# A change to a kernel

A Trainium2 kernel in raw Bass. Each change is traced through the code before it is run; then its result is given, and at the end why.

## The inputs

From the reference program:

~~~python
kernel_name = 'mk_adj_resnorm_d2_adj_r2_6adcec'
_drawn_inputs = setup_inputs
def setup_inputs(seed: int=0):
    np.random.seed(seed)
    _w = jnp.asarray
    def _rec_inputs():
        import jax
        import jax.numpy as jnp
        _gk = jax.random.key(seed)
        x = -0.0002928 + 1 * jax.random.normal(jax.random.fold_in(_gk, 1), (8192, 128), jnp.float32)
        _a = jax.random.bernoulli(jax.random.fold_in(_gk, 2), 0.000488281, (8192, 8192))
        _a = jnp.logical_or(_a, jnp.eye(8192, dtype=bool))
        _af = _a.astype(jnp.float32)
        _af = _af * jax.random.uniform(jax.random.fold_in(_gk, 3), (8192, 8192), jnp.float32, 0.05, 6.10351e-05)
        adj = _af
        return (x, adj)
    x, adj = _rec_inputs()
    def _L0_gnn_setup():
        import jax, jax.numpy as jnp
        import numpy as np
        N_NODES = 8192
        D_FEAT = 128
        key = jax.random.key(seed)
        k1, k2, k3, k4 = jax.random.split(key, 4)
        X = jax.random.normal(k1, (N_NODES, D_FEAT), dtype=jnp.float32)
        A_hat = jax.random.uniform(k2, (N_NODES, N_NODES), dtype=jnp.float32) / N_NODES
        w = jax.random.uniform(k3, (N_NODES,), dtype=jnp.float32)
        W_agg = jax.random.normal(k4, (D_FEAT, D_FEAT), dtype=jnp.float32) / np.sqrt(D_FEAT)
        return {'X': X, 'A_hat': A_hat, 'w': w, 'W_agg': W_agg}
    _L0_gnn_all = _L0_gnn_setup()
    _L0_gnn_in = {k: v for k, v in _L0_gnn_all.items() if k in ('w', 'W_agg')}
    del _L0_gnn_all
    def _L1_gnn_setup():
        import jax, jax.numpy as jnp
        import numpy as np
        N = 8192
        F_IN = 128
        F_OUT = 128
        EPS = 0.0001
        key = jax.random.key(seed)
        k1, k2, k3 = jax.random.split(key, 3)
        features = jax.random.normal(k1, (N, F_IN), dtype=jnp.float32)
        adj = jax.random.uniform(k2, (N, N), dtype=jnp.float32)
        limit = float(np.sqrt(6.0 / (F_IN + F_OUT)))
        weight = jax.random.uniform(k3, (F_IN, F_OUT), dtype=jnp.float32, minval=-limit, maxval=limit)
        return {'features': features, 'adj': adj, 'weight': weight}
    _L1_gnn_all = _L1_gnn_setup()
    _L1_gnn_in = {k: v for k, v in _L1_gnn_all.items() if k in ('weight',)}
    del _L1_gnn_all
    return {'x': x, 'adj': adj, 'L0_gnn_w': _L0_gnn_in['w'], 'L0_gnn_W_agg': _L0_gnn_in['W_agg'], 'L1_gnn_weight': _L1_gnn_in['weight']}
def setup_inputs(seed=0):
    import zlib
    import numpy as np
    out = dict(_drawn_inputs(seed))
    spreads = {}
    factors = {}
    for name, (base, spread) in spreads.items():
        noise = np.random.default_rng([zlib.crc32(name.encode()), seed]).standard_normal(out[name].shape)
        drawn = base * np.exp(spread * noise) if base else spread * noise
        out[name] = jnp.asarray(drawn.astype(out[name].dtype))
    for name, factor in factors.items():
        out[name] = (out[name] * factor).astype(out[name].dtype)
    return out
~~~

## The kernel

This version passes the check below. Lines that stand in the diff are not repeated here, as marked.

~~~python
import numpy as np
import concourse.bass as bass
from concourse import mybir
from contextlib import ExitStack
F32 = mybir.dt.float32
F32R = mybir.dt.float32r
ALU = mybir.AluOpType
ACT = mybir.ActivationFunctionType
AX = mybir.AxisListType
P = 128
N = 8192
D = 128
# ... lines 13 to 37 stand in the diff
        def ps(name, shape):
            return ctx.enter_context(nc.psum_tensor(name, shape, F32))
        def sem(name):
            return ctx.enter_context(nc.semaphore(name))
        x_hi = sb("x_hi", [P, KT, D], F32R)
        x_lo = sb("x_lo", [P, KT, D], F32R)
# ... lines 44 to 52 stand in the diff
        w1 = sb("w1", [P, D])
        w1_row = sb("w1_row", [P, D])
        w_in = sb("w_in", [KT, P])
        exp_w = sb("exp_w", [P, KT])
        gate = sb("gate", [P, SUB + KT])
        keep = sb("keep", [P, KT])
        minus_half = sb("minus_half", [P, SUB])
        x_in = sb("x_in", [P, 2, XT, D])
        agg = sb("agg", [P, ROWS])
        part_out = sb("part_out", [P, ROWS])
        part_in = sb("part_in", [P, ROWS])
        act_out = sb("act_out", [P, SUB, D])
        inv_sum = sb("inv_sum", [P, SUB])
        v = sb("v", [P, SUB, D])
        sq = sb("sq", [P, SUB, D])
        fold = sb("fold", [P, SUB, D // 2])
        y = sb("y", [P, SUB, D])
# ... lines 70 to 86 stand in the diff
        weights_loaded = sem("weights_loaded")
        ident_ready = sem("ident_ready")
        zeros_ready = sem("zeros_ready")
        w_turned = sem("w_turned")
        exp_done = sem("exp_done")
        gate_step = sem("gate_step")
        pool_step = sem("pool_step")
        agg_ready = sem("agg_ready")
        part_ready = sem("part_ready")
        part_stored = sem("part_stored")
        part_loaded = sem("part_loaded")
# ... lines 98 to 103 stand in the diff
            return r * NSB + (NSB - 1) - c
        def at2(a, b, second, c):
            if second:
                return start2(a, b, True) + (NSB - 1 - c)
            return a * (2 * (NSB + 1) - 1) + b * (NSB + 1) + c + n_pass1
        def start2(a, b, second):
            if second:
# ... lines 111 to 196 stand in the diff
                    for c in reversed(range(NSB)):
                        n = at1(r, c)
                        if c == NSB - 2:
                            pe.wait_ge(exp_done, 1)
                            pe.wait_ge(part_ready, r)
                            nc.tensor.matmul(acc_z[:, :], zeros[:, 0:P], zeros[:, :],
                                             start=True, stop=True)
                        pe.wait_ge(x_ready, NSB - c)
# ... lines 205 to 277 stand in the diff
                                                scale=gate[:, bass.ds(nxt * SUB + s, 1)])
                last.then_inc(act_done, 1)
# ... lines 280 to 286 stand in the diff
                last.then_inc(act_done, 1)
# ... lines 288 to 325 stand in the diff
        def _(dve):
            nc.vector.memset(zeros[:, :].bitcast(F32), 0.0).then_inc(zeros_ready, 1)
            dve.wait_ge(exp_done, 1)
            nc.vector.tensor_scalar(exp_w[:, :], exp_w[:, :], 1.0, None, ALU.add).then_inc(gate_step, 1)
            dve.wait_ge(gate_step, 1)
            nc.vector.reciprocal(gate[:, SUB:], exp_w[:, :]).then_inc(gate_step, 1)
# ... lines 332 to 363 stand in the diff
            def inverse(n2):
# ... lines 365 to 393 stand in the diff
        def _(pool):
            g = nc.gpsimd
            g.memset(ident[:, :], 0.0).then_inc(pool_step, 1)
            pool.wait_ge(pool_step, 1)
# ... lines 398 to 418 stand in the diff
            pool.wait_ge(pool_step, NSB + 3)
            def wide(ap):
                return ap.unsqueeze(2).to_broadcast([P, SUB, D])
            def row_sum(step, dst, src):
                half = D // 2
                step(g.tensor_tensor(fold[:, :, 0:half], src[:, :, 0:half], src[:, :, half:D], ALU.add))
                while half > 2:
                    half //= 2
                    step(g.tensor_tensor(fold[:, :, 0:half], fold[:, :, 0:half],
                                         fold[:, :, half:2 * half], ALU.add))
                step(g.tensor_tensor(dst, fold[:, :, 0], fold[:, :, 1], ALU.add))
            def norm(step, dst):
                row_sum(step, mean[:, :], v)
                step(g.tensor_scalar(mean[:, :], mean[:, :], 1.0 / D, None, ALU.mult))
                step(g.tensor_tensor(v[:, :, :], v[:, :, :], wide(mean[:, :]), ALU.subtract))
                step(g.tensor_tensor(sq[:, :, :], v[:, :, :], v[:, :, :], ALU.mult))
                row_sum(step, var[:, :], sq)
                step(g.tensor_scalar(var[:, :], var[:, :], 1.0 / D, LN_EPS, ALU.mult, ALU.add))
                step(g.tensor_tensor(rstd[:, :], var[:, :], minus_half[:, :], ALU.pow))
                return g.tensor_tensor(dst, v[:, :, :], wide(rstd[:, :]), ALU.mult)
            def counter():
                pool.sem_clear(pool_step)
                count = [0]
                def step(ins):
                    count[0] += 1
                    ins.then_inc(pool_step, 1)
                    pool.wait_ge(pool_step, count[0])
                return step, count
            with pool.Fori(0, NROW) as r:
                step, count = counter()
                tiles = bass.ds(r * SUB, SUB)
                pool.wait_ge(part_ready, r + 1)
                pool.dma_start(partial[r], part_out[:, :]).then_inc(part_stored, 16)
                step(g.tensor_tensor(v[:, :, :], x_hi[:, tiles, :].bitcast(F32),
                                     x_lo[:, tiles, :].bitcast(F32), ALU.add))
# ... lines 454 to 459 stand in the diff
                step(g.tensor_copy(z_hi[:, tiles, :], y[:, :, :]))
                pool.wait_ge(part_stored, r * 16 + 16)
                g.tensor_tensor(z_lo[:, tiles, :], y[:, :, :], z_hi[:, tiles, :].bitcast(F32),
# ... lines 463 to 472 stand in the diff
                        step(g.tensor_tensor(v[:, :, :], z_hi[:, tiles, :].bitcast(F32),
                                             z_lo[:, tiles, :].bitcast(F32), ALU.add))
                        pool.dma_start(part_in[:, :], partial[r]).then_inc(part_loaded, 16)
# ... lines 476 to 487 stand in the diff
    from concourse.bass_utils import run_bass_kernel_spmd
    nc = bacc.Bacc("TRN2", target_bir_lowering=False, num_devices=1)
    arrays, args = {}, []
    for name in _INS:
        a = np.ascontiguousarray(inputs[name])
        arrays[name] = a
        args.append(nc.dram_tensor(name, a.shape, mybir.dt.from_np(a.dtype), kind="ExternalInput").ap())
    out = nc.dram_tensor("y_out", (N, D), F32, kind="ExternalOutput").ap()
    build(nc, *args, out)
    return run_bass_kernel_spmd(nc, [arrays], core_ids=[0]).results[0]["y_out"]
~~~

## The check

Each version is built for the chip and then run in the instruction-level simulator with its race detector on. The run must end, and the outputs must be finite and agree with the reference within bounds. A version can fail by a data race, a semaphore race, a deadlock, NaN or inf, wrong values, a read of memory that it has not written, or a refusal by the build. The simulator fills memory that was never written with NaN and refuses most reads of bytes that still belong to an earlier tile.

## Change 1, to the kernel above

~~~diff
--- before.py
+++ after.py
@@ -13,25 +13,30 @@
 ROWS = 512
 SUB = ROWS // P
 NROW = N // ROWS
-KU = 2
-UCOLS = KU * P
-NU = 4
-SCOLS = NU * UCOLS
+TILES = 4
+Q = P // 4
+HALF = ROWS // 2
+GROUPS = HALF // Q
+LCOLS = 2 * P
+SCOLS = 2 * ROWS
 NSB = N // SCOLS
 KT = N // P
-RB = SCOLS // ROWS
-XT = 8
-TSLOTS = 2
+XT = SCOLS // P
+PSLOTS = 2
 LN_EPS = 1e-5
 OUT_EPS = 1e-4
 def build(nc, x, adj, w, w_agg, weight, out):
     assert NROW * ROWS == N and NSB * SCOLS == N and SCOLS == 2 * ROWS and NROW % 4 == 0
     n_pass1 = NROW * NSB
     partial = nc.dram_tensor("partial", (NROW, P, ROWS), F32, kind="Internal").ap()
-    a_units = adj.rearrange("(r s p) (c k) -> r c p s k", s=SUB, p=P, k=UCOLS)
-    x_tiles = x.rearrange("(t p) d -> p t d", p=P)
-    out_tiles = out.rearrange("(r s p) d -> r p s d", s=SUB, p=P)
-    w_rows = w.rearrange("(t p) -> t p", p=P)
+    a_p = adj.rearrange("(r s p) (c k) -> r c p s k", s=SUB, p=P, k=LCOLS)
+    a_d = adj.rearrange("(r g i) (q k) -> r q i g k", g=GROUPS, i=Q, k=P)
+    x_rows = x.rearrange("(r t p) d -> r p t d", t=TILES, p=P)
+    x_quarter = x.rearrange("(r q t i) d -> r q i t d", q=4, t=TILES, i=Q)
+    out_rows = out.rearrange("(r t p) d -> r p t d", t=TILES, p=P)
+    out_quarter = out.rearrange("(r q t i) d -> r q i t d", q=4, t=TILES, i=Q)
+    w_rows = w.rearrange("(r t p) -> t r p", t=TILES, p=P)
+    w_quarter = w.rearrange("(r q t i) -> t r q i", q=4, t=TILES, i=Q)
     with ExitStack() as ctx:
         def sb(name, shape, dt=F32):
             return ctx.enter_context(nc.sbuf_tensor(name, shape, dt))
@@ -44,9 +49,10 @@
         z_hi = sb("z_hi", [P, KT, D], F32R)
         z_lo = sb("z_lo", [P, KT, D], F32R)
         x1_last = sb("x1_last", [P, KT])
-        raw = sb("raw", [P, NU, SUB, UCOLS])
-        a_hi = sb("a_hi", [P, NU, KU, ROWS], F32R)
-        a_lo = sb("a_lo", [P, NU, KU, ROWS], F32R)
+        raw_p = sb("raw_p", [P, 2, SUB, LCOLS])
+        raw_d = sb("raw_d", [P, 2, GROUPS, P])
+        a_hi = sb("a_hi", [P, 2 * TILES, ROWS], F32R)
+        a_lo = sb("a_lo", [P, 2 * TILES, ROWS], F32R)
         ident = sb("ident", [P, P])
         zeros = sb("zeros", [P, ROWS], F32R)
         w0 = sb("w0", [P, D])
@@ -70,17 +76,23 @@
         mean = sb("mean", [P, SUB])
         var = sb("var", [P, SUB])
         rstd = sb("rstd", [P, SUB])
-        turned = ps("turned", [P, TSLOTS, KU, ROWS])
+        turned_p = ps("turned_p", [P, PSLOTS, ROWS])
+        turned_d = ps("turned_d", [P, TILES, HALF])
         acc = ps("acc", [P, 2, ROWS])
         acc_z = ps("acc_z", [P, ROWS])
         sums = acc_z[:, 0:SUB]
         w_cols = acc_z[:, 0:KT]
         dense = ps("dense", [P, SUB, D])
-        raw_loaded = [sem(f"raw_loaded{u}") for u in range(NU)]
-        turn_done = sem("turn_done")
-        hi_done = sem("hi_done")
-        lo_done = sem("lo_done")
-        mul_done = sem("mul_done")
+        p_loaded = [sem(f"p_loaded{v}") for v in range(2)]
+        d_loaded = [sem(f"d_loaded{h}") for h in range(2)]
+        p_turned = sem("p_turned")
+        p_hi = sem("p_hi")
+        p_lo = sem("p_lo")
+        p_mul = sem("p_mul")
+        d_turned = sem("d_turned")
+        d_hi = sem("d_hi")
+        d_lo = sem("d_lo")
+        d_mul = sem("d_mul")
         x_loaded = [sem(f"x_loaded{b}") for b in range(2)]
         x_ready = sem("x_ready")
         w_loaded = sem("w_loaded")
@@ -98,6 +110,7 @@
         dense_done = sem("dense_done")
         inv_done = sem("inv_done")
         act_done = sem("act_done")
+        act_read = sem("act_read")
         row_out = sem("row_out")
         y_stored = sem("y_stored")
         def at1(r, c):
@@ -111,86 +124,109 @@
                 return a * (2 * (NSB + 1) - 1) + b * (NSB + 1) + (n_pass1 + NSB)
             return a * (2 * (NSB + 1)) + b * (NSB + 1) + n_pass1
         def multiplied_before(n):
-            return n * NU + NU
+            return n * 2 + 2
         block = ctx.enter_context(nc.Block())
         @block.sync
         def _(sp):
             def load(n, r, c):
-                for u in range(NU):
-                    sp.wait_ge(turn_done, n * NU + (u + 1))
-                    sp.dma_start(raw[:, u], a_units[r, c * NU + u]).then_inc(raw_loaded[u], 16)
+                for h in range(2):
+                    sp.wait_ge(d_turned, n * 2 + (h + 1))
+                    for q in range(4):
+                        sp.dma_start(raw_d[q * Q:(q + 1) * Q, h], a_d[r * 2 + h, c * XT + q]
+                                     ).then_inc(d_loaded[h], 16)
+                    sp.wait_ge(p_turned, n * TILES + 2 * (h + 1))
+                    sp.dma_start(raw_p[:, h], a_p[r, c * (XT // 2) + (2 + h)]
+                                 ).then_inc(p_loaded[h], 16)
             with sp.Fori(0, NROW) as r:
                 with sp.Fori(0, NSB) as k:
                     load(r * NSB + k, r, k * -1 + (NSB - 1))
             with sp.Fori(0, NROW // 4) as a:
-                with sp.Fori(0, 2) as b:
+                for b in range(2):
                     with sp.Fori(a, NSB) as c:
                         load(at2(a, b, False, c), a * 2 + b, c)
                     with sp.Fori(0, a + 1) as j:
-                        load(start2(a, b, True) + j, a * -2 + b * -1 + (NROW - 1),
-                             j * -1 + (NSB - 1))
+                        load(start2(a, b, True) + j, a * -2 + (NROW - 1 - b), j * -1 + (NSB - 1))
         @block.tensor
         def _(pe):
-            def turn(n, u):
-                slot = u % TSLOTS
-                pe.wait_ge(raw_loaded[u], n * 16 + 16)
-                for kk in range(KU):
-                    for s in range(SUB):
-                        last = nc.tensor.transpose(turned[:, slot, kk, s * P:(s + 1) * P],
-                                                   raw[:, u, s, kk * P:(kk + 1) * P], ident[:, :])
-                last.then_inc(turn_done, 1)
-            def product(dst, left, right, start=False, stop=False):
-                return nc.tensor.matmul(dst, left, right, start=start, stop=stop,
+            def turn(n, j):
+                pe.wait_ge(p_loaded[j // 2], n * 16 + 16)
+                for s in range(SUB):
+                    last = nc.tensor.transpose(
+                        turned_p[:, j % PSLOTS, s * P:(s + 1) * P],
+                        raw_p[:, j // 2, s, (j % 2) * P:(j % 2 + 1) * P], ident[:, :])
+                last.then_inc(p_turned, 1)
+            def product(dst, left, right, start=False):
+                return nc.tensor.matmul(dst, left, right, start=start, stop=False,
                                         skip_group_check=True)
-            def turn_ahead(n, u):
-                pe.wait_ge(lo_done, n * NU + (u + 1))
-                ahead = u + TSLOTS
-                turn(n + ahead // NU, ahead % NU)
-            def multiply(n, u, c, dst, hi, lo, start, stop, z_too=None, ahead_if=None):
-                tiles = [(c * NU + u) * KU + kk for kk in range(KU)]
-                pe.wait_ge(hi_done, n * NU + (u + 1))
-                for kk, t in enumerate(tiles):
-                    product(dst, lo[:, t, :], a_hi[:, u, kk, :], start=start and kk == 0)
-                    product(dst, hi[:, t, :], a_hi[:, u, kk, :])
+            def three(dst, hi, lo, t, at, start=False):
+                product(dst, lo[:, t, :], a_hi[at], start=start)
+                product(dst, hi[:, t, :], a_hi[at])
+                return product(dst, hi[:, t, :], a_lo[at])
+            def multiply_p(n, j, c, dst, hi, lo, start, z_too=None, ahead_if=None):
+                t, at = c * XT + TILES + j, (slice(None), TILES + j, slice(None))
+                pe.wait_ge(p_hi, n * TILES + (j + 1))
+                product(dst, lo[:, t, :], a_hi[at], start=start)
+                product(dst, hi[:, t, :], a_hi[at])
+                pe.wait_ge(p_lo, n * TILES + (j + 1))
+                ahead = j + PSLOTS
                 if ahead_if is None:
-                    turn_ahead(n, u)
+                    turn(n + ahead // TILES, ahead % TILES)
                 else:
-                    pe.wait_ge(lo_done, n * NU + (u + 1))
                     with pe.If(ahead_if):
-                        turn_ahead(n, u)
+                        turn(n + ahead // TILES, ahead % TILES)
                 if z_too is not None:
                     with pe.If(z_too):
-                        for kk, t in enumerate(tiles):
-                            product(acc_z[:, :], z_lo[:, t, :], a_hi[:, u, kk, :])
-                            product(acc_z[:, :], z_hi[:, t, :], a_hi[:, u, kk, :])
-                            product(acc_z[:, :], z_hi[:, t, :], a_lo[:, u, kk, :])
-                for kk, t in enumerate(tiles):
-                    last = product(dst, hi[:, t, :], a_lo[:, u, kk, :], stop=stop and kk == KU - 1)
-                last.then_inc(mul_done, 1)
-            def dense_layer(count, weights):
+                        three(acc_z[:, :], z_hi, z_lo, t, at)
+                product(dst, hi[:, t, :], a_lo[at]).then_inc(p_mul, 1)
+            def multiply_d(n, h, c, dst, hi, lo, z_too=None):
+                rows = slice(h * HALF, (h + 1) * HALF)
+                pe.wait_ge(d_lo, n * 2 + (h + 1))
+                if z_too is not None:
+                    with pe.If(z_too):
+                        for t in range(TILES):
+                            three(acc_z[:, rows], z_hi, z_lo, c * XT + t, (slice(None), t, rows))
+                for t in range(TILES):
+                    last = three(dst[:, rows], hi, lo, c * XT + t, (slice(None), t, rows))
+                last.then_inc(d_mul, 1)
+            def multiply(n, c, dst, hi, lo, start, z_too=None, ahead_if=None, between=None):
+                for h in range(2):
+                    for j in (2 * h, 2 * h + 1):
+                        multiply_p(n, j, c, dst, hi, lo, start and j == 0, z_too,
+                                   ahead_if if h else None)
+                    multiply_d(n, h, c, dst, hi, lo, z_too)
+                    if between and h == 0:
+                        between()
+            def dense_layer(count, weights, odd):
                 pe.wait_ge(agg_ready, count + 2)
                 pe.wait_ge(act_done, count)
-                for s in range(SUB):
-                    last = nc.tensor.matmul(dense[:, s, :], agg[:, s * P:(s + 1) * P], weights[:, :],
+                for t in range(TILES):
+                    last = nc.tensor.matmul(dense[:, t, :], agg_tile(odd, t), weights[:, :],
                                             start=True, stop=True)
                 return last
-            def row_sums(count):
+            def row_sums(count, odd):
                 pe.wait_ge(agg_ready, count + 2)
-                for s in range(SUB):
-                    nc.tensor.matmul(sums[:, s:s + 1], agg[:, s * P:(s + 1) * P],
-                                     ident[:, D - 1:D], start=True, stop=True)
-            pe.sem_inc(turn_done, NU)
-            pe.sem_inc(mul_done, NU)
+                for t in range(TILES):
+                    nc.tensor.matmul(sums[:, t:t + 1], agg_tile(odd, t), ident[:, D - 1:D],
+                                     start=True, stop=True)
+            def agg_tile(odd, t):
+                if odd:
+                    return agg[:, t * P:(t + 1) * P]
+                return agg[:, :].rearrange("p (q t i) -> p t q i", q=4, t=TILES)[:, t]
+            pe.sem_inc(p_turned, TILES)
+            pe.sem_inc(p_mul, TILES)
+            pe.sem_inc(d_turned, 2)
+            pe.sem_inc(d_mul, 2)
+            pe.sem_inc(act_read, 1)
             pe.sem_inc(agg_ready, 2)
             pe.sem_inc(act_done, 1)
             pe.sem_inc(row_out, 1)
             pe.wait_ge(ident_ready, 1)
-            pe.wait_ge(w_loaded, 16)
+            pe.wait_ge(w_loaded, 16 * 2 * TILES)
             nc.tensor.transpose(w_cols, w_in[:, :], ident[0:KT, 0:KT]).then_inc(w_turned, 1)
             pe.wait_ge(zeros_ready, 1)
             pe.wait_ge(weights_loaded, 48)
-            for u in range(TSLOTS):
-                turn(0, u)
+            for j in range(PSLOTS):
+                turn(0, j)
             with pe.Fori(0, NROW // 2) as a:
                 for b in range(2):
                     r = a * 2 + b
@@ -205,73 +241,88 @@
                         if c < NSB - 1:
                             with pe.If(c < a):
                                 pe.wait_ge(row_out, 2 * c + 3)
-                        for u in range(NU):
-                            first, last = c == NSB - 1 and u == 0, c == 0 and u == NU - 1
-                            if first:
-                                pe.wait_ge(agg_ready, r + 1)
-                            multiply(n, u, c, acc[:, b, :], x_hi, x_lo, first, last,
-                                     z_too=(c < a) if c < NSB - 1 else None)
-                            if c == NSB - 1 and u == 1:
-                                if b == 0:
-                                    with pe.If(a > 0):
-                                        dense_layer(r, w0).then_inc(dense_done, 1)
-                                else:
-                                    dense_layer(r, w0).then_inc(dense_done, 1)
-            dense_layer(NROW, w0).then_inc(dense_done, 1)
-            def finish2(count):
-                row_sums(count)
-                dense_layer(count, w1).then_inc(dense_done, 1)
+                        first = c == NSB - 1
+                        if first:
+                            pe.wait_ge(agg_ready, r + 1)
+                        def finish0():
+                            if b:
+                                dense_layer(r, w0, 0).then_inc(dense_done, 1)
+                            else:
+                                with pe.If(a > 0):
+                                    dense_layer(r, w0, 1).then_inc(dense_done, 1)
+                        multiply(n, c, acc[:, b, :], x_hi, x_lo, first, None if first else c < a,
+                                 between=finish0 if first else None)
+            dense_layer(NROW, w0, 1).then_inc(dense_done, 1)
+            def finish2(count, odd):
+                row_sums(count, odd)
+                dense_layer(count, w1, odd).then_inc(dense_done, 1)
             def block2(a, b, second):
-                before = a * 4 + b * 2 + (NROW + second)
+                before = a * 4 + (NROW + 2 * b + second)
+                def finish():
+                    if second:
+                        finish2(before, b)
+                    elif b:
+                        finish2(before, 1)
+                    else:
+                        with pe.If(a > 0):
+                            finish2(before, 0)
+                def superblock(c):
+                    pe.wait_ge(row_out, min(2 * c + 3, NROW + 1))
+                    def between():
+                        if second and c == NSB - 1:
+                            finish()
+                        elif not second and c < NROW // 4:
+                            with pe.If_eq(a, c):
+                                finish()
+                    end = second and b and c == NSB - NROW // 4
+                    multiply(at2(a, b, second, c), c, acc[:, second, :], z_hi, z_lo, False,
+                             ahead_if=(a < NROW // 4 - 1) if end else None, between=between)
+                pe.wait_ge(agg_ready, before + 1)
+                nc.tensor.matmul(acc[:, second, :], zeros[:, 0:P], zeros[:, :], start=True, stop=True)
                 for c in reversed(range(NSB)) if second else range(NSB):
-                    n = at2(a, b, second, c)
-                    def superblock():
-                        pe.wait_ge(row_out, min(2 * c + 3, NROW + 1))
-                        for u in range(NU):
-                            end = second and c == NSB - NROW // 4 and u >= NU - TSLOTS
-                            multiply(n, u, c, acc[:, second, :], z_hi, z_lo, False,
-                                     False,
-                                     ahead_if=(a * 2 + b < NROW // 2 - 1) if end else None)
-                            if c == NSB - 1 and u == TSLOTS - 1:
-                                if second:
-                                    finish2(before)
-                                else:
-                                    with pe.If(a * 2 + b > 0):
-                                        finish2(before)
-                    if c == NSB - 1:
-                        superblock()
+                    if (c == NSB - 1) if second else (c >= NROW // 4 - 1):
+                        superblock(c)
+                    elif second and c < NSB - NROW // 4:
+                        continue
                     else:
-                        with pe.If(c >= a if not second else c + a >= NSB - 1):
-                            superblock()
+                        with pe.If(c + a > NSB - 2 if second else a < c + 1):
+                            superblock(c)
             with pe.Fori(0, NROW // 4) as a:
-                with pe.Fori(0, 2) as b:
+                for b in range(2):
                     for second in (0, 1):
-                        done = a * 4 + b * 2 + (NROW + second)
-                        pe.wait_ge(agg_ready, done + 1)
-                        nc.tensor.matmul(acc[:, second, :], zeros[:, 0:P], zeros[:, :],
-                                         start=True, stop=True)
                         block2(a, b, second)
-            finish2(2 * NROW)
+            finish2(2 * NROW, 0)
         @block.scalar
         def _(act):
-            act.dma_start(w_in[:, :], w_rows).then_inc(w_loaded, 16)
+            for t in range(TILES):
+                act.dma_start(w_in[t::XT, :], w_quarter[t, 0::2]).then_inc(w_loaded, 16)
+                act.dma_start(w_in[TILES + t::XT, :], w_rows[t, 1::2]).then_inc(w_loaded, 16)
             act.dma_start(w0[:, :], w_agg).then_inc(weights_loaded, 16)
             act.dma_start(w1[:, :], weight).then_inc(weights_loaded, 16)
             act.dma_start(w1_row[:, :], weight[D - 1:D, :].to_broadcast([P, D])
                           ).then_inc(weights_loaded, 16)
             act.wait_ge(w_turned, 1)
             nc.scalar.activation(exp_w[:, :], w_cols, ACT.Exp, scale=-1.0).then_inc(exp_done, 1)
-            def high(n, u):
-                act.wait_ge(turn_done, n * NU + (u + 1 + NU))
-                act.wait_ge(mul_done, n * NU + (u + 1))
-                nc.scalar.activation(a_hi[:, u], turned[:, u % TSLOTS], ACT.Copy
-                                     ).then_inc(hi_done, 1)
+            def high_p(n, j):
+                act.wait_ge(p_turned, n * TILES + (j + 1 + TILES))
+                act.wait_ge(p_mul, n * TILES + (j + 1))
+                nc.scalar.activation(a_hi[:, TILES + j], turned_p[:, j % PSLOTS], ACT.Copy
+                                     ).then_inc(p_hi, 1)
+            def high_d(n, h):
+                act.wait_ge(d_turned, n * 2 + (h + 3))
+                act.wait_ge(d_mul, n * 2 + (h + 1))
+                nc.scalar.activation(a_hi[:, 0:TILES, h * HALF:(h + 1) * HALF], turned_d[:, :, :],
+                                     ACT.Copy).then_inc(d_hi, 1)
+            def high(n, h):
+                high_p(n, 2 * h)
+                high_p(n, 2 * h + 1)
+                high_d(n, h)
             def aggregate(nxt, b):
-                act.wait_ge(mul_done, multiplied_before(nxt * NSB))
+                act.wait_ge(d_mul, multiplied_before(nxt * NSB))
                 nc.scalar.activation(agg[:, :], acc[:, b, :], ACT.Copy).then_inc(agg_ready, 1)
             def relu0(nxt):
                 act.wait_ge(dense_done, nxt)
-                act.wait_ge(row_out, nxt)
+                act.wait_ge(act_read, nxt)
                 act.wait_ge(gate_step, 3)
                 for s in range(SUB):
                     last = nc.scalar.activation(act_out[:, s, :], dense[:, s, :], ACT.Relu,
@@ -280,7 +331,7 @@
             def relu1(n2):
                 act.wait_ge(dense_done, n2 + NROW)
                 act.wait_ge(inv_done, n2)
-                act.wait_ge(row_out, n2 + NROW)
+                act.wait_ge(act_read, n2 + NROW)
                 for s in range(SUB):
                     last = nc.scalar.activation(act_out[:, s, :], dense[:, s, :], ACT.Relu,
                                                 scale=inv_sum[:, s:s + 1])
@@ -288,38 +339,36 @@
             with act.Fori(0, NROW // 2) as a:
                 for b in range(2):
                     r = a * 2 + b
-                    for u in range(TSLOTS):
-                        high(r * NSB, u)
+                    high(r * NSB, 0)
                     if b:
                         aggregate(r, 0)
                     else:
                         with act.If(a > 0):
                             aggregate(r, 1)
-                    for u in range(TSLOTS, NU):
-                        high(r * NSB, u)
+                    high(r * NSB, 1)
                     if b:
                         relu0(r)
                     else:
                         with act.If(a > 0):
                             relu0(r)
                     with act.Fori(1, NSB) as k:
-                        for u in range(NU):
-                            high(r * NSB + k, u)
+                        for h in range(2):
+                            high(r * NSB + k, h)
             aggregate(NROW, 1)
             relu0(NROW)
             with act.Fori(0, NROW // 4) as a:
-                with act.Fori(0, 2) as b:
+                for b in range(2):
                     for second in (0, 1):
-                        before = a * 4 + b * 2 + second
+                        before = a * 4 + (2 * b + second)
                         left = a + 1 if second else NSB - a
                         with act.Fori(0, left) as j:
-                            for u in range(NU):
-                                high(start2(a, b, second) + j, u)
-                            with act.If(j < 1 if second else j + 1 >= left):
-                                if second:
+                            for h in range(2):
+                                high(start2(a, b, second) + j, h)
+                            with act.If(j < 1):
+                                if b or second:
                                     relu1(before)
                                 else:
-                                    with act.If(a * 2 + b > 0):
+                                    with act.If(a > 0):
                                         relu1(before)
             relu1(NROW)
         @block.vector
@@ -332,32 +381,44 @@
             dve.wait_ge(gate_step, 2)
             nc.vector.tensor_scalar(keep[:, :], gate[:, SUB:], -1.0, 2.0, ALU.mult, ALU.add
                                     ).then_inc(gate_step, 1)
-            def low(n, u):
-                dve.wait_ge(hi_done, n * NU + (u + 1))
-                nc.vector.tensor_tensor(a_lo[:, u], turned[:, u % TSLOTS],
-                                        a_hi[:, u].bitcast(F32), ALU.subtract).then_inc(lo_done, 1)
+            def low_p(n, j):
+                dve.wait_ge(p_hi, n * TILES + (j + 1))
+                nc.vector.tensor_tensor(a_lo[:, TILES + j], turned_p[:, j % PSLOTS],
+                                        a_hi[:, TILES + j].bitcast(F32), ALU.subtract
+                                        ).then_inc(p_lo, 1)
+            def low(n, h):
+                rows = slice(h * HALF, (h + 1) * HALF)
+                dve.wait_ge(d_loaded[h], n * 64 + 64)
+                dve.wait_ge(d_lo, n * 2 + h)
+                nc.vector.transpose(
+                    turned_d[:, :, :].rearrange("p t (g i) -> p t g i", g=GROUPS),
+                    raw_d[:, h].rearrange("p g (t i) -> p t g i", t=TILES)).then_inc(d_turned, 1)
+                low_p(n, 2 * h)
+                low_p(n, 2 * h + 1)
+                dve.wait_ge(d_hi, n * 2 + (h + 1))
+                nc.vector.tensor_tensor(a_lo[:, 0:TILES, rows], turned_d[:, :, :],
+                                        a_hi[:, 0:TILES, rows].bitcast(F32), ALU.subtract
+                                        ).then_inc(d_lo, 1)
             def save_part(nxt):
-                dve.wait_ge(mul_done, multiplied_before(nxt * NSB))
+                dve.wait_ge(d_mul, multiplied_before(nxt * NSB))
                 dve.wait_ge(row_out, nxt)
                 nc.vector.tensor_copy(part_out[:, :], acc_z[:, :]).then_inc(part_ready, 1)
             with dve.Fori(0, NROW // 2) as a:
                 for b in range(2):
                     r = a * 2 + b
-                    for u in range(TSLOTS):
-                        low(r * NSB, u)
+                    low(r * NSB, 0)
                     if b:
                         save_part(r)
                     else:
                         with dve.If(a > 0):
                             save_part(r)
-                    for u in range(TSLOTS, NU):
-                        low(r * NSB, u)
+                    low(r * NSB, 1)
                     with dve.Fori(1, NSB) as k:
-                        for u in range(NU):
-                            low(r * NSB + k, u)
+                        for h in range(2):
+                            low(r * NSB + k, h)
             save_part(NROW)
             def aggregate(n2, nxt, which):
-                dve.wait_ge(mul_done, multiplied_before(nxt))
+                dve.wait_ge(d_mul, multiplied_before(nxt))
                 dve.wait_ge(part_loaded, n2 * 16)
                 nc.vector.tensor_tensor(agg[:, :], acc[:, which, :], part_in[:, :],
                                         ALU.add).then_inc(agg_ready, 1)
@@ -365,29 +426,24 @@
                 dve.wait_ge(dense_done, n2 + NROW)
                 nc.vector.reciprocal(inv_sum[:, :], sums).then_inc(inv_done, 1)
             with dve.Fori(0, NROW // 4) as a:
-                with dve.Fori(0, 2) as b:
+                for b in range(2):
                     for second in (0, 1):
-                        before = a * 4 + b * 2 + second
+                        before = a * 4 + (2 * b + second)
                         left = a + 1 if second else NSB - a
                         begin = start2(a, b, second)
+                        def previous(what, *args):
+                            if b or second:
+                                what(*args)
+                            else:
+                                with dve.If(a > 0):
+                                    what(*args)
                         with dve.Fori(0, left) as j:
-                            n = begin + j
-                            for u in range(TSLOTS):
-                                low(n, u)
-                            with dve.If(j < 1 if second else j + 1 >= left):
-                                if second:
-                                    aggregate(before, begin, 0)
-                                else:
-                                    with dve.If(a * 2 + b > 0):
-                                        aggregate(before, begin, 1)
-                            for u in range(TSLOTS, NU):
-                                low(n, u)
-                            with dve.If(j < 1 if second else j + 1 >= left):
-                                if second:
-                                    inverse(before)
-                                else:
-                                    with dve.If(a * 2 + b > 0):
-                                        inverse(before)
+                            low(begin + j, 0)
+                            with dve.If(j < 1):
+                                previous(aggregate, before, begin, 1 - second)
+                            low(begin + j, 1)
+                            with dve.If(j < 1):
+                                previous(inverse, before)
             aggregate(NROW, n_pass1 + NROW // 2 * (NSB + 1), 1)
             inverse(NROW)
         @block.gpsimd
@@ -398,21 +454,24 @@
             g.affine_select(out=ident[:, :], in_=ident[:, :], compare_op=ALU.not_equal, fill=1.0,
                             base=0, pattern=[[-1, P]], channel_multiplier=1).then_inc(ident_ready, 1)
             g.memset(minus_half[:, :], -0.5).then_inc(pool_step, 1)
-            for k in range(2):
-                c = NSB - 1 - k
-                pool.dma_start(x_in[:, k], x_tiles[:, c * XT:(c + 1) * XT, :]).then_inc(x_loaded[k], 16)
+            def load_x(k):
+                r = 2 * (NSB - 1 - k)
+                for q in range(4):
+                    pool.dma_start(x_in[q * Q:(q + 1) * Q, k % 2, 0:TILES], x_quarter[r, q]
+                                   ).then_inc(x_loaded[k % 2], 16)
+                pool.dma_start(x_in[:, k % 2, TILES:XT], x_rows[r + 1]).then_inc(x_loaded[k % 2], 16)
+            load_x(0)
+            load_x(1)
             for k in range(NSB):
                 tiles = slice((NSB - 1 - k) * XT, (NSB - k) * XT)
-                pool.wait_ge(x_loaded[k % 2], 16 * (k // 2) + 16)
+                pool.wait_ge(x_loaded[k % 2], 80 * (k // 2) + 80)
                 g.tensor_copy(x_hi[:, tiles, :], x_in[:, k % 2]).then_inc(pool_step, 1)
                 pool.wait_ge(pool_step, 3 + k)
                 g.tensor_tensor(x_lo[:, tiles, :], x_in[:, k % 2], x_hi[:, tiles, :].bitcast(F32),
                                 ALU.subtract).then_inc(x_ready, 1)
                 if k + 2 < NSB:
                     pool.wait_ge(x_ready, k + 1)
-                    c = NSB - 3 - k
-                    pool.dma_start(x_in[:, k % 2], x_tiles[:, c * XT:(c + 1) * XT, :]
-                                   ).then_inc(x_loaded[k % 2], 16)
+                    load_x(k + 2)
             pool.wait_ge(weights_loaded, 48)
             g.tensor_tensor(w1[:, :], w1[:, :], w1_row[:, :], ALU.subtract).then_inc(pool_step, 1)
             pool.wait_ge(gate_step, 3)
@@ -454,6 +513,7 @@
                 step(g.tensor_tensor(v[:, :, :], v[:, :, :], wide(keep[:, tiles]), ALU.mult))
                 pool.wait_ge(act_done, r + 2)
                 step(g.tensor_tensor(v[:, :, :], v[:, :, :], act_out[:, :, :], ALU.add))
+                pool.sem_inc(act_read, 1)
                 step(norm(step, y[:, :, :]))
                 step(g.tensor_copy(x1_last[:, tiles], y[:, :, D - 1]))
                 step(g.memset(y[:, :, D - 1:D], 1.0))
@@ -463,10 +523,10 @@
                                 ALU.subtract).then_inc(row_out, 1)
             pool.wait_ge(part_stored, NROW * 16)
             with pool.Fori(0, NROW // 4) as a:
-                with pool.Fori(0, 2) as b:
+                for b in range(2):
                     for second in (0, 1):
-                        g2 = a * 4 + b * 2 + second
-                        r = a * -2 + b * -1 + (NROW - 1) if second else a * 2 + b
+                        g2 = a * 4 + (2 * b + second)
+                        r = a * -2 + (NROW - 1 - b) if second else a * 2 + b
                         tiles = bass.ds(r * SUB, SUB)
                         step, count = counter()
                         pool.wait_ge(agg_ready, g2 + (NROW + 2))
@@ -476,12 +536,17 @@
                         step(g.tensor_copy(v[:, :, D - 1], x1_last[:, tiles]))
                         pool.wait_ge(act_done, g2 + (NROW + 2))
                         step(g.tensor_scalar(sq[:, :, :], act_out[:, :, :], OUT_EPS, None, ALU.add))
+                        pool.sem_inc(act_read, 1)
                         step(g.tensor_tensor(v[:, :, :], v[:, :, :], sq[:, :, :], ALU.add))
-                        pool.wait_ge(y_stored, g2 * 16)
+                        pool.wait_ge(y_stored, a * 160 + (0, 64, 80, 96)[2 * b + second])
                         step(norm(step, y[:, :, :]))
-                        pool.sem_inc(row_out, 1)
-                        pool.dma_start(out_tiles[r], y[:, :, :]).then_inc(y_stored, 16)
-            pool.wait_ge(y_stored, NROW * 16)
+                        if (second + b) % 2:
+                            pool.dma_start(out_rows[r], y[:, :, :]).then_inc(y_stored, 16)
+                        else:
+                            for q in range(4):
+                                pool.dma_start(out_quarter[r, q], y[q * Q:(q + 1) * Q]
+                                               ).then_inc(y_stored, 16)
+            pool.wait_ge(y_stored, NROW // 4 * 160)
 _INS = ["x", "adj", "L0_gnn_w", "L0_gnn_W_agg", "L1_gnn_weight"]
 def kernel(**inputs):
     import concourse.bacc as bacc
~~~

### Trace

**Step 1. Hunks in order.**
- Constants and views: `TILES=4`, `Q=32`, `HALF=256`, `GROUPS=8`, `LCOLS=256`, `SCOLS=1024`, `XT=8`, `PSLOTS=2`; new views of adj, x, out and w.
- SBUF: `raw` becomes `raw_p` and `raw_d`; `a_hi`/`a_lo` become `[P, 8, 512]`.
- PSUM: `turned` becomes `turned_p` and `turned_d`. Semaphores split into `p_*` and `d_*`; `act_read` is new.
- SP: four quarter loads plus one `raw_p` load per half.
- PE: `multiply_p`, `multiply_d`, `agg_tile`, moved finishes, b unrolled, no stop flags.
- ACT: w loads, `high_p`, `high_d`, relu waits on `act_read`.
- DVE: `nc.vector.transpose` into `turned_d`; aggregate and inverse moved to `j < 1`.
- Pool: five x loads per superblock, `act_read` increments, `row_out` increment dropped in pass 2, quartered stores.

**Step 2. Space.** SBUF: `raw` took 4·4·256·4 = 16 KiB; `raw_p` and `raw_d` take 8 KiB each, and the `a_*` sizes do not change. PSUM: `turned_p` 2 banks, `turned_d` 4·256·4 = 4 KiB = 2 banks, `acc` 2, `acc_z` 1, `dense` 1. The total is 8, exactly full.

**Step 3. Does the D path give the right transpose?** `raw_d[q*32+i, h, g, k]` holds row (2r+h)·256+g·32+i, column (8c+q)·128+k. Both transpose views run as p, t, g, i. The Trainium skill's VectorE page says this transpose works on independent 32×32 blocks, so `turned_d[q*32+e, t, g*32+i]` receives column (8c+q)·128+t·32+e. Tile t, partition q·32+e is therefore node q·128+t·32+e of the superblock's first 512. `x_quarter[r, q]` with even r places the same node there. The P path takes columns 1024c+512+128j, matching `x_rows[r+1]` in tiles 4 to 7. Rows keep natural order in both paths, so the halves of `acc` agree.

**Step 4. Do outputs follow that permutation?** For an even row block `agg_tile` picks columns q·128+t·32+i, giving partition q·32+i; an odd block is natural. Pass 1: b=1 finishes row 2a with odd=0; b=0 finishes an odd row with 1; row 15 finishes with 1. Pass 2 blocks (b, second) have parity 0, 1, 1, 0. `finish2(before, b)` for second, 1 for (1,0), 0 for (0,0), and 0 at the end all name the previous block correctly. Stores use `out_rows` when `(second + b) % 2`, that is, for odd rows. For w, partition 8·sb+t receives even-block quarter data and 8·sb+4+t odd data, so the gate columns match.

**Step 5. Are the new operands legal?** `w_in[t::XT, :]` is [8,128] while `w_quarter[t, 0::2]` is [8,4,32]: equal counts, unequal ranks. The stationary `agg_tile` is [P,4,32] for a 128-partition output. Whether the builder compares shapes or counts is not printed, and the Trainium skill does not say. Dim 0 alone selects partitions in both. This remains a residual risk, with no line that refuses it. The transpose output is 4-byte PSUM, which VectorE may write.

**Step 6. P semaphores.** `p_turned` and `p_mul` start at 4. `raw_p[:, h]` reload waits 4n+2h+2, which equals turn(n-1, 2h+1) finished. `high_p(n,j)` waits `p_turned` 4n+j+5 and `p_mul` 4n+j+1: this trip's turn, and the previous trip's product. At n=0, j=0 these are 5 and 1. `turn(n, j+2)` reuses bank j%2 after `p_lo` ≥ 4n+j+1, itself after `p_hi`, so ScalarE and VectorE are both finished with it. The z products precede the incrementing product on PE.

**Step 7. D semaphores.** `d_turned` and `d_mul` start at 2. The reload waits 2n+h+1. Four loads give 64, and the transpose waits 64n+64, so no partial count can pass; the next four cannot issue earlier. One `turned_d` serves both halves: is it overwritten early? `dve.wait_ge(d_lo, n * 2 + h)` follows the previous subtract, which followed `d_hi`. That orders both readers and removes a bank collision. `high_d` waits 2n+h+1 on `d_mul`, so `a_hi` and then `a_lo` are free.

**Step 8. Can the queues lock?** PE order is p0, p1, d0, p2, p3, d1. turn(n,2) is issued in p0, turn(n,3) in p1, turn(n+1,0) in p2. `raw_p[0]` for n+1 needs turn(n,1) and transpose (n,0), both earlier. DVE's low(n,0) needs `high_p` 0, 1 and `high_d` 0, in ACT's own order. The aggregate after half 0 waits for 2n+2, previous trips only; PE's finish follows d0, before d1, and inverse or relu follows half 1. No cycle appears.

**Step 9. Pass 2 trips.** First block a covers c=a..7; c≥3 is unconditional as a≤3. Second covers c=7 down to 7-a, and `c + a > NSB - 2` agrees. First-block n is 17a+9b+c+128: a=0 begins at 128; a=3, b=1, second, c=4 gives 196+3 = 199, the last of 200. There `ahead_if` is a<3, false, so no turn lacks a load. `If_eq(a, c)` places the finish on the first superblock, where DVE has `j < 1`.

**Step 10. Does dropping `row_out` in pass 2 strand a wait?** PE waits at most 17 = 1+16, reached in pass 1; ACT now uses `act_read`. `relu1(1)` waits 17, all sixteen pass-1 reads; `relu1(n2)` waits n2+16, so block n2-2 was read. Each `pool.sem_inc(act_read, 1)` follows a `step` whose wait proves completion. `inv_sum` is guarded by `dense_layer`'s `act_done` wait.

**Step 11. Stores and agg.** `y_stored` per a: 64+16+16+64 = 160, prefixes 0, 64, 80, 96; the last is 640. Each wait demands every earlier store. `agg` is rewritten after `d_mul` covers the whole previous block, which contains the earlier dense reads in PE order. x loads: 5·16 = 80, waited as 80·(k//2)+80. w: 8·16 = 128.

**Step 12. Does the missing stop matter?** `start` clears and overwrites the full 512 columns at j=0 before the D halves accumulate without start. The Trainium skill's PSUM page says `last_mm` has no observable effect, and the products carry `skip_group_check=True`. ScalarE reads `acc` after `d_mul`, so the values are complete.

**Step 13. Weighing.** No certain fault was found. The riskiest new access is the single `turned_d`, closed by `dve.wait_ge(d_lo, n * 2 + h)` behind `d_hi`. What remains is a builder refusal over the rank mismatch in the w loads or the split stationary operand. The forecast is a pass.

Verdict before the run: it passes the check (chance of passing: 77 in 100).

### Result

The version was refused by the build.

~~~text
AssertionError: matmul: the stationary operand (lhsT) lowers to [[512, 128], [128, 4], [1, 32]], which must be a [K, M] pattern with exactly one free dimension (got 3 dims including the partition dim); slice or rearrange lhsT so its free dims merge (the compiler back end: "RHS AP can only have one free dimension")
  line 253, in _: multiply(n, c, acc[:, b, :], x_hi, x_lo, first, None if first else c < a,
  line 198, in multiply: between()
  line 249, in finish0: dense_layer(r, w0, 0).then_inc(dense_done, 1)
  line 203, in dense_layer: last = nc.tensor.matmul(dense[:, t, :], agg_tile(odd, t), weights[:, :],
~~~

## Trying a fix

Step 5 named this operand but found no line that refuses it: `agg_tile` with `odd` 0 lowers to free dims [128, 4] and [1, 32], where `lhsT` allows one. Writing even blocks into `agg` permuted makes tiles adjacent. Separately, `pe.If_eq(a, c)` needs a register; `a` is a loop value.

~~~diff
--- before.py
+++ after.py
@@ -126,4 +126,9 @@
         def multiplied_before(n):
             return n * 2 + 2
+        def agg_views(odd, *sources):
+            if odd:
+                return [agg[:, :], *sources]
+            return [agg[:, :].rearrange("p (t q i) -> p q t i", q=4, t=TILES),
+                    *[s.rearrange("p (q t i) -> p q t i", q=4, t=TILES) for s in sources]]
         block = ctx.enter_context(nc.Block())
         @block.sync
@@ -210,7 +215,5 @@
                                      start=True, stop=True)
             def agg_tile(odd, t):
-                if odd:
-                    return agg[:, t * P:(t + 1) * P]
-                return agg[:, :].rearrange("p (q t i) -> p t q i", q=4, t=TILES)[:, t]
+                return agg[:, t * P:(t + 1) * P]
             pe.sem_inc(p_turned, TILES)
             pe.sem_inc(p_mul, TILES)
@@ -273,5 +276,5 @@
                             finish()
                         elif not second and c < NROW // 4:
-                            with pe.If_eq(a, c):
+                            with pe.If(a >= c):
                                 finish()
                     end = second and b and c == NSB - NROW // 4
@@ -320,5 +323,6 @@
             def aggregate(nxt, b):
                 act.wait_ge(d_mul, multiplied_before(nxt * NSB))
-                nc.scalar.activation(agg[:, :], acc[:, b, :], ACT.Copy).then_inc(agg_ready, 1)
+                dst, src = agg_views(b, acc[:, b, :])
+                nc.scalar.activation(dst, src, ACT.Copy).then_inc(agg_ready, 1)
             def relu0(nxt):
                 act.wait_ge(dense_done, nxt)
@@ -418,9 +422,9 @@
                             low(r * NSB + k, h)
             save_part(NROW)
-            def aggregate(n2, nxt, which):
+            def aggregate(n2, nxt, which, odd):
                 dve.wait_ge(d_mul, multiplied_before(nxt))
                 dve.wait_ge(part_loaded, n2 * 16)
-                nc.vector.tensor_tensor(agg[:, :], acc[:, which, :], part_in[:, :],
-                                        ALU.add).then_inc(agg_ready, 1)
+                dst, left_in, right_in = agg_views(odd, acc[:, which, :], part_in[:, :])
+                nc.vector.tensor_tensor(dst, left_in, right_in, ALU.add).then_inc(agg_ready, 1)
             def inverse(n2):
                 dve.wait_ge(dense_done, n2 + NROW)
@@ -441,9 +445,9 @@
                             low(begin + j, 0)
                             with dve.If(j < 1):
-                                previous(aggregate, before, begin, 1 - second)
+                                previous(aggregate, before, begin, 1 - second, b)
                             low(begin + j, 1)
                             with dve.If(j < 1):
                                 previous(inverse, before)
-            aggregate(NROW, n_pass1 + NROW // 2 * (NSB + 1), 1)
+            aggregate(NROW, n_pass1 + NROW // 2 * (NSB + 1), 1, 0)
             inverse(NROW)
         @block.gpsimd
~~~

Column q·128+t·32+i of an even block now lands at t·128+q·32+i, so each `lhsT` is one run. The parity is `b` in both passes and 0 at the end. A first-block superblock runs only for `a` at most `c`, so `a >= c` selects equality there. The new writes have three free dims, which should be legal. The unequal ranks in the `w_in` loads and the strided `nc.vector.transpose`, built later, may hide another refusal. Chance of passing: 62 in 100.

The patched version passed the check.

The patched version passed in the simulator and was not run on a chip. The patch cures the fault: even blocks reach `agg` already permuted, no wait is added, and no part of the change is given up. The `odd` arguments remain but no longer choose anything in `agg_tile`. The `w_in` loads and `nc.vector.transpose` were not refused. No printed message objects to `pe.If_eq(a, c)`, and no run tested that hunk alone.

## Why change 1 failed

The message supplies the rule that decides the case: a matmul's stationary operand must have exactly one free dimension. Before the change, `agg[:, s * P:(s + 1) * P]` satisfied it, because the rows of a tile lay side by side. The instructions that fill `agg`, a copy in pass 1 and an add in pass 2, may spread their writes over several free dimensions, so the permutation can stand there. Whether `pe.If_eq` refuses a loop value rests on the try's word; `a >= c` takes the same branch.

On a chip. The build refuses this version, so no program exists and nothing reaches a chip.

The trace in hindsight. Step 5 went wrong. It wrote "The stationary `agg_tile` is [P,4,32] for a 128-partition output", then treated the question as one of shape against count and let it pass as "a residual risk, with no line that refuses it". It never asked whether the two free dimensions merge; the printed `rearrange` with `[:, t]` shows that they do not. The diff introduces the only stationary operand with two free dimensions: the other stationary operands there are contiguous slices, which was a reason to weigh this one far more heavily.

Step 4 followed `agg_tile` only for its values; that mapping is right, and the repair reproduces it. Step 9 likewise asked where `If_eq(a, c)` places the finish, not whether it accepts a loop value. Step 13 named the split stationary operand but ranked it below a pass.

Step 5's other doubt, the rank mismatch between `w_in[t::XT, :]` and `w_quarter[t, 0::2]`, was no fault for the check: the patched version leaves those loads as they were and passes.

To carry over. When a change rearranges a matmul's stationary operand, write out its [step, count] pairs and check that the free dimensions merge into one; if they do not, the permutation can be done where the operand is written.
